# A change to a kernel

A Trainium2 kernel in raw Bass. Each change is traced through the code before it is run; then its result is given, and at the end why.

## The inputs

From the reference program:

~~~python
kernel_name = 'mk_xattn_ffn_d4_seqx_r8_1363f0'
~~~

The reference program's inputs, by name, type and shape:

~~~text
x: float32 [16, 128, 256]
ctx_2048: float32 [16, 128, 256]
mask_1xSxS2_ff0: float32 [1, 128, 128]
mask_BxS2_ff1: float32 [16, 128]
L0_xattn_Wq: float32 [256, 2048]
L0_xattn_bq: float32 [2048]
L0_xattn_Wk: float32 [256, 512]
L0_xattn_bk: float32 [512]
L0_xattn_Wv: float32 [256, 512]
L0_xattn_bv: float32 [512]
L0_xattn_Wo: float32 [2048, 256]
L0_xattn_qn_w: float32 [128]
L0_xattn_kn_w: float32 [128]
L0_ffn_w_gate: float32 [256, 1024]
L0_ffn_w_up: float32 [256, 1024]
L0_ffn_w_down: float32 [1024, 256]
L1_xattn_Wq: float32 [256, 256]
L1_xattn_bq: float32 [256]
L1_xattn_Wk: float32 [256, 256]
L1_xattn_bk: float32 [256]
L1_xattn_Wv: float32 [256, 256]
L1_xattn_bv: float32 [256]
L1_xattn_Wqf: float32 [64, 16]
L1_xattn_Wkf: float32 [64, 16]
L1_xattn_Wo: float32 [256, 256]
L1_xattn_bo: float32 [256]
L1_ffn_wg_router: float32 [32, 256]
L1_ffn_w_gate: float32 [32, 256, 176]
L1_ffn_w_up: float32 [32, 256, 176]
L1_ffn_w_down: float32 [32, 176, 256]
L1_ffn_ws_gate: float32 [256, 352]
L1_ffn_ws_up: float32 [256, 352]
L1_ffn_ws_down: float32 [352, 256]
L2_xattn_wq: float32 [256, 256]
L2_xattn_bq: float32 [256]
L2_xattn_wkv: float32 [512, 256]
L2_xattn_bkv: float32 [512]
L2_xattn_wp: float32 [256, 256]
L2_xattn_bp: float32 [256]
L2_ffn_w_gating: float32 [2, 256, 1024]
L2_ffn_w_linear: float32 [1024, 256]
L3_xattn_Wq: float32 [512, 256]
L3_xattn_Wk: float32 [256, 64]
L3_xattn_Wv: float32 [256, 64]
L3_xattn_Wsk: float32 [256, 64]
L3_xattn_Wsv: float32 [256, 64]
L3_xattn_Wo: float32 [256, 256]
L3_ffn_gate_w: float32 [1024, 256]
L3_ffn_gate_b: float32 [1024]
L3_ffn_val_w: float32 [1024, 256]
L3_ffn_val_b: float32 [1024]
L3_ffn_out_w: float32 [256, 1024]
L3_ffn_out_b: float32 [256]
~~~

## The kernel

This version passes the check below. Parts that the changes do not touch are left out, as marked.

~~~python
import concourse.bass as bass
from concourse import mybir
from contextlib import ExitStack
F32 = mybir.dt.float32
BF16 = mybir.dt.bfloat16
FP8 = mybir.dt.float8e4
I32 = mybir.dt.int32
U32 = mybir.dt.uint32
ALU = mybir.AluOpType
ACT = mybir.ActivationFunctionType
AX = mybir.AxisListType
B, S, H = 16, 128, 256
P = 128
T = B * S
# ... lines 15 to 17 left out
class Stage(ExitStack):
# ... lines 19 to 21 left out
    def __exit__(self, *error):
        if self.sems and error[0] is None:
# ... lines 24 to 34 left out
class Signal:
    def __init__(self, ctx, nc, name, per=1, credit=0):
        self.sem = ctx.enter_context(nc.semaphore(name))
        self.per, self.credit = per, credit
        if isinstance(ctx, Stage):
            ctx.sems.append(self.sem)
    def at(self, t, k=0):
        value = t * self.per + (self.credit + k + 1)
        assert not isinstance(value, int) or value > 0
        return value
def tile_cols(t, width, count=1):
    return bass.ds(t * width, width * count)
def layernorm(nc, mem, name, keep=False, loads=None):
    ctx = Stage(nc)
    with ctx:
        def sb(what, shape, dt=F32):
            return ctx.enter_context(nc.sbuf_tensor(f"{name}_{what}", shape, dt))
        mean, diff, var, rstd, shift = (sb(w, [P, B]) for w in ("mean", "diff", "var", "rstd", "shift"))
        xn = sb("xn", [P, 4, H])
        turned = [ctx.enter_context(nc.psum_tensor(f"{name}_turned{j}", [P, H], F32)) for j in range(4)]
# ... lines 55 to 61 left out
        with nc.Block() as block:
            @block.sync
            def _(sp):
                for target, source in loads[1] if loads else ():
                    sp.dma_start(target, source).then_inc(loads[0].sem, 16)
# ... lines 67 to 101 left out
            def _(act):
                act.sem_inc(moved.sem, 4)
                with act.Fori(0, B // 4) as t:
                    for j in range(4):
                        act.wait_ge(turn_done.sem, turn_done.at(t, j))
                        act.activation(mem.xnt[:, :, bass.ds((t * 4 + j) * P, P)],
                                       turned[j][:, :].rearrange("p (c s) -> p c s", c=HC), ACT.Copy).then_inc(moved.sem, 1)
def gqa_attention(nc, mem, load_first, load_behind, fill):
    NH, NKV, D = 16, 4, 128
    G = NH // NKV
    EPS = 1e-6
    ctx = Stage(nc)
    with ctx:
        def sb(what, shape, dt=F32):
            return ctx.enter_context(nc.sbuf_tensor(f"ga_{what}", shape, dt))
        def bank(what):
            return ctx.enter_context(nc.psum_tensor(f"ga_{what}", [P, 512], F32))
# ... lines 119 to 121 left out
        xt, ct = sb("xt", [P, 2, HC, P]), sb("ct", [P, 2, HC, P])
# ... lines 123 to 125 left out
        q_tok = sb("q_tok", [P, 2, G * D])
        qt = sb("qt", [P, 2, G * P])
# ... lines 128 to 135 left out
        weight = sb("weight", [P, 1])
        proj = [bank(f"proj{j}") for j in range(2)]
        turned, turned_p, mixed, summed = bank("turned"), bank("turned_p"), bank("mixed"), bank("summed")
# ... lines 139 to 141 left out
        units = [(0,), (1,)] + [(t, t + 1) for t in range(2, B, 2)]
        unit_of = {t: u for u, tiles in enumerate(units) for t in tiles}
        unit_out = [turned_p[:, 0:H], turned_p[:, H:2 * H], mixed[:, :]] + [turned[:, :]] * 6
        unit_slot = {0: 3, 1: 4, 3: 5, 4: 6, 5: 7, 7: 8}
        row_turned, row_moved = Signal(ctx, nc, "ga_row_turned"), Signal(ctx, nc, "ga_row_moved")
        row_stat = Signal(ctx, nc, "ga_row_stat")
        staged = signal("staged", 2)
# ... lines 149 to 159 left out
        k_moved = signal("k_moved", 1)
        q_moved = signal("q_moved", NKV, 2)
# ... lines 162 to 171 left out
        summed_s = signal("summed", NKV, 4)
# ... lines 173 to 175 left out
        LAST = 2 * NKV - 1
        K_FIRST, Q_FIRST, V_FIRST = 1, 2, 3
        def number(n, last=False):
            b, g = divmod(n, NKV)
# ... lines 180 to 185 stand in the diff
            with engine.Fori(1, B // 2 - 1) as t:
                for n in range(LAST + 1):
                    slot(t, n, False, False)
            for n in range(LAST + 1):
                slot(B // 2 - 1, n, False, n > LAST - NKV)
        with nc.Block() as block:
# ... lines 192 to 196 left out
            def _(pool):
# ... lines 198 to 200 left out
                def stage(t, b):
                    pool.wait_ge(projected.sem, projected.at(t, 6 * (b - 1) + 2))
                    cols = bass.ds((t * 2 + b) * P, P)
                    pool.tensor_copy(ct[:, b % 2, :, :], mem.ctxt[:, :, cols]).then_inc(staged.sem, 1)
                    pool.tensor_copy(xt[:, b % 2, :, :], mem.xnt[:, :, cols]).then_inc(staged.sem, 1)
# ... lines 206 to 217 left out
                def root_rows(g):
                    first_norm.root(pool, g, g * GROUP, (g + 1) * GROUP)
                def slot(t, n, first, last):
                    b, g = divmod(n, NKV)
                    opening = isinstance(t, int) and t == 0
                    if g == 0 and not last:
                        if opening:
                            pool.wait_ge(row_moved.sem, row_moved.at(unit_of[b + 1]))
                        stage(t, b + 1)
                    if not first:
                        norm(t, n - 1)
                    if opening and n in (2, 4):
                        root_rows(1 + n // 2)
                    if g == 2 and not last:
                        root_k(t, b + 1)
                    if not (last and g == NKV - 1):
                        root_q(t, n + 1)
                    if opening and n == LAST:
# ... lines 236 to 247 stand in the diff
            def _(pe):
                for s in (projected, turn_k, turn_q, scored_s, turn_p, mixed_s, summed_s):
                    pe.sem_inc(s.sem, s.credit)
                pe.sem_inc(projected.sem, 1)
                def turn_rows(u):
                    tiles = units[u]
                    pe.wait_ge(first_norm.normed.sem, first_norm.normed.at(tiles[-1]))
                    for c in range(HC):
                        for k, t in enumerate(tiles):
                            place = c * len(tiles) + k
                            last = pe.transpose(unit_out[u][:, place * P:(place + 1) * P], xn[:, t % GROUP, c * P:(c + 1) * P], mem.ident[:, :])
                    last.then_inc(row_turned.sem, 1)
                def project(t, m, lhs, weight):
                    pe.wait_ge(tok.sem, tok.at(t, m - 2))
                    for c in range(HC):
                        last = pe.matmul(proj[m % 2][:, :], lhs[:, c, :], weight[:, c, :], start=(c == 0), stop=(c == HC - 1))
                    last.then_inc(projected.sem, 1)
                def project_vk(t, b, m):
# ... lines 266 to 275 stand in the diff
                        pe.wait_ge(mem.q_loaded[n].sem, 16 * 2)
                    project(t, number(n, last), xt[:, b % 2, :, :], w.wq[:, :, g * G * D:(g + 1) * G * D])
                def transpose_k(t, b):
                    pe.wait_ge(k_scaled.sem, k_scaled.at(t, b))
                    pe.wait_ge(q_moved.sem, q_moved.at(t, NKV * b - 1))
                    for h in range(NKV):
                        last = pe.transpose(turned[:, h * P:(h + 1) * P], k_rms[:, h * D:(h + 1) * D], mem.ident[:, :])
                    last.then_inc(turn_k.sem, 1)
# ... lines 284 to 295 stand in the diff
                    pe.wait_ge(q_moved.sem, q_moved.at(t, n))
                    pe.wait_ge(masked.sem, masked.at(t, n - 2))
                    for h in range(G):
                        last = pe.matmul(scored[n % 2][:, h * P:(h + 1) * P], qt[:, n % 2, h * P:(h + 1) * P], kt[:, b % 2, g, :],
                                         start=True, stop=True)
                    last.then_inc(scored_s.sem, 1)
                def transpose_prob(t, n):
                    pe.wait_ge(normed.sem, normed.at(t, n))
                    pe.wait_ge(p_moved.sem, p_moved.at(t, 2 * n - 1))
                    for h in range(G):
                        last = pe.transpose(turned_p[:, h * P:(h + 1) * P], prob[:, n % 2, h * P:(h + 1) * P], mem.ident[:, :])
                    last.then_inc(turn_p.sem, 1)
                def mix(t, n):
                    b, g = divmod(n, NKV)
                    pe.wait_ge(out_moved.sem, out_moved.at(t, n - 1))
                    for part in range(2):
                        cols = slice(part * 2 * P, (part + 1) * 2 * P)
                        pe.wait_ge(p_moved.sem, p_moved.at(t, 2 * n + part))
                        last = pe.matmul(mixed[:, cols], v[:, b % 2, g * D:(g + 1) * D], prob_t[:, cols], start=True, stop=True)
                    last.then_inc(mixed_s.sem, 1)
                def sum_out(t, n):
                    b, g = divmod(n, NKV)
                    if isinstance(t, int) and t == 0 and n == 0:
# ... lines 319 to 322 left out
                    for h in range(g * G, (g + 1) * G):
                        last = pe.matmul(summed[:, 0:H], out_t[:, h, :], w.wo[:, h, :], start=(h == 0), stop=(h == NH - 1))
                    last.then_inc(summed_s.sem, 1)
                def slot(t, n, first, last):
                    b, g = divmod(n, NKV)
# ... lines 328 to 335 stand in the diff
                        sum_out(t, n - 2)
                    if not first:
                        transpose_prob(t, n - 1)
                    if more:
                        transpose_q(t, n + 1, last and g == NKV - 2)
                    if not first:
                        mix(t, n - 1)
# ... lines 343 to 364 stand in the diff
                sum_out(t, LAST - 1)
                mix(t, LAST)
                sum_out(t, LAST)
            @block.vector
            def _(dve):
                for s in (tok, k_scaled, q_moved, masked, inverted, p_moved, added):
                    dve.sem_inc(s.sem, s.credit)
# ... lines 372 to 382 stand in the diff
                    first_norm.shifts(dve, g, g * GROUP, (g + 1) * GROUP)
                def bias(t, m, out, row):
                    dve.wait_ge(projected.sem, projected.at(t, m))
                    dve.tensor_tensor(out, proj[m % 2][:, :], row, ALU.add).then_inc(tok.sem, 1)
                def bias_q(t, n, last=False):
# ... lines 388 to 390 left out
                    if isinstance(t, int) and t == 0 and n < NKV:
                        dve.wait_ge(mem.q_loaded[n].sem, 16 * 2)
                    bias(t, number_in(t, n, last), q_tok[:, n % 2, :], w.bq[:, g * G * D:(g + 1) * G * D])
                def bias_vk(t, b, m):
# ... lines 395 to 398 left out
                    bias(t, m + 1, k_tok[:, :], w.bk[:, :])
                def mean_k(t, b):
                    dve.wait_ge(squared_k.sem, squared_k.at(t, b))
                    dve.tensor_scalar(k_sum[:, :], k_sum[:, :], 1.0 / D, EPS, ALU.mult, ALU.add).then_inc(meaned_k.sem, 1)
                def scale_k(t, b):
                    dve.wait_ge(rooted_k.sem, rooted_k.at(t, b))
                    dve.wait_ge(turn_k.sem, turn_k.at(t, b - 1))
                    dve.tensor_tensor(k_rms[:, :].rearrange("p (h d) -> p h d", h=NKV), k_tok[:, :].rearrange("p (h d) -> p h d", h=NKV),
                                      k_inv[:, :].unsqueeze(2).to_broadcast([P, NKV, D]), ALU.mult).then_inc(k_scaled.sem, 1)
                def mean_q(t, n):
                    dve.wait_ge(squared_q.sem, squared_q.at(t, n))
                    dve.tensor_scalar(q_sum[:, n % 2, :], q_sum[:, n % 2, :], 1.0, D * EPS, ALU.mult, ALU.add).then_inc(meaned_q.sem, 1)
# ... lines 411 to 417 stand in the diff
                    dve.wait_ge(exped.sem, exped.at(t, n - 2))
                    for h in range(G):
                        part = slice(h * P, (h + 1) * P)
# ... lines 421 to 436 left out
                def add(t, b):
                    row = mem.x_tile(t * 2 + b)
                    dve.wait_ge(summed_s.sem, summed_s.at(t, NKV * b + NKV - 1))
                    dve.tensor_tensor(row, row, summed[:, 0:H], ALU.add).then_inc(added.sem, 1)
                    dve.wait_ge(added.sem, added.at(t, b))
                    dve.bn_stats(mem.stats_tile(t * 2 + b), row).then_inc(stat.sem, 1)
                def slot(t, n, first, last):
                    b, g = divmod(n, NKV)
                    early = isinstance(t, int) and t == 0
                    more = not (last and g == NKV - 1)
# ... lines 447 to 453 stand in the diff
                    if g == 2 and not last:
                        mean_k(t, b + 1)
                    if not first:
# ... lines 457 to 462 left out
                        bias_vk(t, b + 1, 6 * (b + 1))
                    if g == 1 and not (early and b == 0):
                        add(t, b - 1)
# ... lines 466 to 486 stand in the diff
                move_prob(t, LAST)
                add(t, 1)
            @block.scalar
            def _(act):
# ... lines 491 to 494 left out
                def norm_rows(u):
                    for t in units[u]:
                        if t >= GROUP:
                            act.wait_ge(row_turned.sem, row_turned.at(unit_of[t - GROUP]))
                        first_norm.norm(act, t, t // GROUP)
                def move_rows(u):
                    tiles = units[u]
                    act.wait_ge(row_turned.sem, row_turned.at(u))
                    act.activation(mem.xnt[:, :, tiles[0] * P:(tiles[-1] + 1) * P],
                                   unit_out[u].rearrange("p (c s) -> p c s", c=HC), ACT.Copy).then_inc(row_moved.sem, 1)
# ... lines 505 to 518 left out
                def move_k(t, b):
                    act.wait_ge(turn_k.sem, turn_k.at(t, b))
                    act.wait_ge(scored_s.sem, scored_s.at(t, NKV * (b - 2) + NKV - 1))
                    act.activation(kt[:, b % 2, :, :].rearrange("p h k -> p (h k)"), turned[:, :], ACT.Copy, scale=weight[:, 0:1]).then_inc(k_moved.sem, 1)
                def exps(t, n):
# ... lines 524 to 526 left out
                    for h in range(G):
                        part = slice(h * P, (h + 1) * P)
                        last = act.activation(prob[:, n % 2, part], score[:, n % 2, part], ACT.Exp, bias=neg_max[:, n % 2, h:h + 1],
# ... lines 530 to 536 left out
                def slot(t, n, first, last):
                    b, g = divmod(n, NKV)
                    early = isinstance(t, int) and t == 0
                    if early and n - 1 in unit_slot:
                        move_rows(unit_slot[n - 1])
# ... lines 542 to 551 stand in the diff
                        move_k(t, b + 1)
                    if early and n == LAST:
                        move_rows(unit_slot[n])
                norm_rows(0)
                move_rows(0)
                norm_rows(1)
                norm_rows(2)
# ... lines 559 to 567 stand in the diff
    I = 1024
    N2 = I // 2
    Q = I // 4
    ctx = Stage(nc)
    with ctx:
        def sb(what, shape, dt=F32):
            return ctx.enter_context(nc.sbuf_tensor(f"sf_{what}", shape, dt))
        def bank(what):
            return ctx.enter_context(nc.psum_tensor(f"sf_{what}", [P, 512], F32))
# ... lines 577 to 579 left out
        xt = sb("xt", [P, HC, P])
# ... lines 581 to 591 left out
        turned = [bank(f"turned{j}") for j in range(2)]
        down = bank("down")
        staged = signal("staged")
# ... lines 595 to 606 left out
        with nc.Block() as block:
            @block.gpsimd
            def _(pool):
                with pool.Fori(0, B) as t:
                    pool.wait_ge(gated.sem, gated.at(t, -1))
                    pool.tensor_copy(xt[:, :, :], mem.xnt[:, :, bass.ds(t * P, P)]).then_inc(staged.sem, 1)
            @block.tensor
            def _(pe):
# ... lines 615 to 617 left out
                def gate_up(t):
                    pe.wait_ge(staged.sem, staged.at(t))
# ... lines 620 to 646 left out
            def _(act):
# ... lines 648 to 658 left out
                def move(t):
                    act.wait_ge(downed.sem, downed.at(t, -1))
                    for n in range(2):
                        act.wait_ge(turn.sem, turn.at(t, n))
                        act.activation(ht[:, 4 * n:4 * n + 4, :].rearrange("p c s -> p (c s)"), turned[n][:, :], ACT.Copy).then_inc(moved.sem, 1)
# ... lines 664 to 723 left out
NE, TOPK, FE, FS = 32, 6, 176, 352
# ... lines 725 to 728 left out
SLOT_TILES = T * TOPK // P + NE
DROPPED = 4 * SLOTS
PACKED = HC * 2 * FE + 2 * H
# ... lines 732 to 735 left out
SUMS = 2
# ... lines 737 to 748 left out
        self.tensor, self.at = tensor, 0
# ... lines 750 to 764 left out
class Router:
# ... lines 766 to 770 left out
        self.mem = mem
# ... lines 772 to 777 left out
        self.picks, self.before = sb("picks", [P, B, NE], BF16), sb("before", [P, B + 1, NE], BF16)
# ... lines 779 to 794 left out
        self.turned, self.moved = signal("turned"), signal("moved")
        self.logged, self.softened, self.exped = signal("logged"), signal("softened"), signal("exped")
        self.picked, self.ranked, self.lated, self.placed = signal("picked"), signal("ranked"), signal("lated"), signal("placed")
        self.counted, self.owned, self.spread, self.listed = signal("counted"), signal("owned"), signal("spread"), signal("listed")
# ... lines 799 to 838 left out
    def turn(self, pe, n):
# ... lines 840 to 847 left out
        last.then_inc(self.turned.sem, 1)
    def move(self, act, n):
        act.wait_ge(self.turned.sem, self.turned.at(n))
# ... lines 851 to 965 left out
def linear_attention(nc, mem, router):
    NH, D, F = 16, 16, 64
    TG = GROUP
    GT = TG * P
    D1 = D + 1
    FC = NH * F // P
    G = GROUPS
    ctx = Stage(nc)
    with ctx:
        def sb(what, shape, dt=F32):
            return ctx.enter_context(nc.sbuf_tensor(f"la_{what}", shape, dt))
        def bank(what):
            return ctx.enter_context(nc.psum_tensor(f"la_{what}", [P, 512], F32))
# ... lines 979 to 981 left out
        qt, kt = sb("qt", [P, HC, GT]), sb("kt", [P, HC, GT])
# ... lines 983 to 993 left out
        value, pair, mix, turned = bank("value"), bank("pair"), bank("mix"), bank("turned")
        router.pairs, router.scores = bank("route"), bank("scores")
        NP = 2 * HC + FC
        ready, staged = signal("ready"), signal("staged")
# ... lines 998 to 1002 left out
        turn, t_moved, summed = signal("turn"), signal("t_moved"), signal("summed")
# ... lines 1004 to 1008 left out
        with nc.Block() as block:
# ... lines 1010 to 1030 left out
            def _(pe):
# ... lines 1032 to 1034 left out
                def project(t, n, pairs):
                    behind(pe, moved, t * NP + n - 2)
                    if n < 2:
                        behind(pe, masked, 2 * TG * t - 2 + n)
                    for c, (lhs, rhs) in enumerate(pairs):
                        last = pe.matmul(proj[n % 2][:, :], lhs, rhs, start=(c == 0), stop=(c == len(pairs) - 1))
                    last.then_inc(projected.sem, 1)
# ... lines 1042 to 1113 left out
            def _(act):
                for t in range(G):
                    g = t - 1
                    for n in range(NP):
                        act.wait_ge(projected.sem, projected.at(t * NP + n))
                        if n < 2 * HC:
                            out, bias = ((qt, w.bq), (kt, w.bk))[n // HC]
# ... lines 1121 to 1204 left out
def moe(nc, mem, A, router, norm):
    KC = -(-FS // P)
    REST = FS - (KC - 1) * P
    EC = 2
    LAST = SLOT_TILES - 1
    AHEAD = 2
    ctx = Stage(nc)
    with ctx:
        def sb(what, shape, dt=F32):
            return ctx.enter_context(nc.sbuf_tensor(f"moe_{what}", shape, dt))
        def bank(what):
            return ctx.enter_context(nc.psum_tensor(f"moe_{what}", [P, 512], F32))
# ... lines 1217 to 1226 left out
        loads = [(w.sg[:, :, :], part(A["L1_ffn_ws_gate"])), (w.su[:, :, :], part(A["L1_ffn_ws_up"]))]
        for c in range(0, FS, P):
            rows = min(P, FS - c)
# ... lines 1230 to 1234 left out
        early = Arena(places[:, AHEAD * PACKED:])
# ... lines 1236 to 1242 left out
        wq, wp = (scratch.take([P, HC * H]).rearrange("p (c n) -> p c n", c=HC) for _ in range(2))
# ... lines 1244 to 1247 left out
        xt = sb("xt", [P, 2, HC, P])
# ... lines 1249 to 1251 left out
        turned, down, pairs, scores = bank("turned"), bank("down"), bank("pairs"), bank("scores")
# ... lines 1253 to 1284 left out
        keyed, k_moved = signal("keyed"), signal("k_moved")
# ... lines 1286 to 1300 left out
        with nc.Block() as block:
# ... lines 1302 to 1377 left out
            def _(pe):
                def gate_up(u):
                    g, k = divmod(u, KC)
                    rows = P if k < KC - 1 else REST
# ... lines 1382 to 1387 left out
                def go_down(t):
# ... lines 1389 to 1392 left out
                    for k in range(KC):
                        rows = P if k < KC - 1 else REST
# ... lines 1395 to 1498 left out
            def _(act):
                def silu(u):
                    rows = P if u % KC < KC - 1 else REST
# ... lines 1502 to 1555 left out
            def _(dve):
                def multiply(u):
                    rows = P if u % KC < KC - 1 else REST
# ... lines 1559 to 1649 left out
class RowsNorm:
    def __init__(self, nc, ctx, name, mem, sb, rows, out, values):
        self.mem, self.rows, self.out, self.values = mem, rows, out, values
# ... lines 1653 to 1679 left out
    def norm(self, act, t, n):
        act.wait_ge(self.shifted.sem, self.shifted.at(n))
        act.activation(self.rows(t // GROUP)[:, t % GROUP, :], self.mem.x[:, t, :], ACT.Identity,
                       bias=self.shift[:, t:t + 1], scale=self.rstd[:, t:t + 1]).then_inc(self.normed.sem, 1)
# ... lines 1684 to 1701 left out
        act.activation(row, row, ACT.Identity, bias=bias, scale=self.scale[:, t:t + 1]).then_inc(self.lifted.sem, 1)
# ... lines 1703 to 1715 left out
        self.pairs, self.ident, self.loaded, self.turned = pairs, mem.ident, loaded, turned
# ... lines 1717 to 1751 left out
def cross_attention(nc, mem, norm):
    NH, D = 16, 16
# ... lines 1754 to 1756 left out
    G = GROUPS
    LASTB = B - 1
    ctx = Stage(nc)
    with ctx:
# ... lines 1761 to 1769 left out
        qt = sb("qt", [P, HC, T])
        own8, own = sb("own8", [P, 2 * UH]), sb("own", [P, UH])
        kd = sb("kd", [P, 2, HC, UH, P])
        top, bias = sb("top", [P, U, UH]), sb("bias", [P, U, UH])
# ... lines 1774 to 1779 left out
        turned = [bank(f"turned{j}") for j in range(2)]
# ... lines 1781 to 1784 left out
        projected, q_moved = signal("projected"), signal("q_moved")
        spread, scored, topped = signal("spread"), signal("scored"), signal("topped")
# ... lines 1787 to 1793 left out
        with nc.Block() as block:
# ... lines 1795 to 1815 left out
            def _(pe):
# ... lines 1817 to 1824 left out
                def project(g):
                    pe.wait_ge(moved_x.sem, moved_x.at(2 * g + 1))
                    for m in range(HC):
                        behind(pe, q_moved, HC * (g - 1) + m)
                        for c in range(HC):
                            last = pe.matmul(query[m][:, :], w.wqt[:, c, m * P:(m + 1) * P], xg[:, g % 2, c, :], start=(c == 0), stop=(c == HC - 1))
                        last.then_inc(projected.sem, 1)
                def scores(t, c):
# ... lines 1833 to 1835 left out
                    for half in range(2):
                        k = 2 * c + half
                        rows = slice(half * SPLIT, (half + 1) * SPLIT)
# ... lines 1839 to 1975 left out
            def _(dve):
# ... lines 1977 to 1990 left out
                def round_mixed(t):
                    sums = od[:, :].rearrange("p (h d) -> p h d", h=NH)
# ... lines 1993 to 2045 left out
        self.loaded, self.loads = loaded, loads
# ... lines 2047 to 2073 left out
def gelu_ffn(nc, mem):
# ... lines 2075 to 2080 left out
    G = B // TG
# ... lines 2082 to 2084 left out
    ctx = Stage(nc)
    with ctx:
        def sb(what, shape, dt=BF16):
            return ctx.enter_context(nc.sbuf_tensor(f"gf_{what}", shape, dt))
        def bank(what, banks=1):
            return ctx.enter_context(nc.psum_tensor(f"gf_{what}", [P, banks, 512], F32))
# ... lines 2091 to 2301 left out
def window_projections(nc, mem):
    TG = 4
    GT = TG * P
    NP = 4
    ctx = Stage(nc)
    with ctx:
        def sb(what, shape, dt=F32):
            return ctx.enter_context(nc.sbuf_tensor(f"wp_{what}", shape, dt))
        def bank(what):
            return ctx.enter_context(nc.psum_tensor(f"wp_{what}", [P, 512], F32))
# ... lines 2312 to 2320 left out
        staged = signal("staged", 2 * TG)
# ... lines 2322 to 2410 left out
def window_attention(nc, mem, norm):
    U = NB
    QUAD = 4
# ... lines 2414 to 2419 left out
    ctx = Stage(nc)
    with ctx:
        def sb(what, shape, dt=F32):
            return ctx.enter_context(nc.sbuf_tensor(f"wa_{what}", shape, dt))
        def bank(what):
            return ctx.enter_context(nc.psum_tensor(f"wa_{what}", [P, 512], F32))
# ... lines 2426 to 2441 left out
        turned = [bank(f"turned{j}") for j in range(2)]
# ... lines 2443 to 2465 left out
        with nc.Block() as block:
            @block.gpsimd
            def _(pool):
                pool.memset(v[:, :, :, WV:], 0.0).then_inc(padded.sem, 1)
                def spread(t, j, c):
                    if c == 0:
                        pool.wait_ge(scored.sem, scored.at(t, (j - 2) * U + U - 1))
                    query = w.q[:, c, bass.ds((t * 2 + j) * S, S)].rearrange("p (i q) -> p i q", q=QB).unsqueeze(2).to_broadcast([P, NB, 4, QB])
                    own = w.own[:, :].unsqueeze(1).unsqueeze(3).to_broadcast([P, NB, 4, QB])
                    pool.tensor_tensor(qd[:, j % 2, :, c * (P // 2):(c + 1) * (P // 2)].rearrange("p i (m q) -> p i m q", q=QB),
                                       query, own, ALU.mult).then_inc(made.sem, 1)
# ... lines 2477 to 2501 left out
            def _(pe):
# ... lines 2503 to 2505 left out
                def scores(t, j, k):
# ... lines 2507 to 2511 left out
                    for x in range(QUAD):
                        for r in (first, first + 1):
                            kv_half, pair = divmod(r, 2)
                            rows = slice((2 * pair + kv_half) * 32, (2 * pair + kv_half + 1) * 32)
# ... lines 2516 to 2649 left out
            def _(dve):
# ... lines 2651 to 2661 left out
                def normalize(t, j, u):
# ... lines 2663 to 2665 left out
                    sums = back[:, :].rearrange("p (x k d) -> p x k d", x=QUAD, k=4)
# ... lines 2667 to 2711 left out
            def _(sp):
# ... lines 2713 to 2720 left out
                def realign(t, j):
                    start = sp.snap((t * 2 + j) * (P * H))
                    rows = mem.mixed.rearrange("t n -> (t n)")[bass.ds(start, P * H)].rearrange("(t n) -> t n", n=H)
# ... lines 2724 to 2741 left out
class TernaryWeights:
    def __init__(self, nc, ctx, name, matrices, loaded, low, total):
        def sb(what, shape, dt=F32):
            return ctx.enter_context(nc.sbuf_tensor(f"{name}_{what}", shape, dt))
        M = len(matrices)
        self.matrices, self.loaded = matrices, loaded
        self.sums, self.ones = sb("sums", [P, M]), sb("ones", [P, P])
# ... lines 2749 to 2753 left out
        self.summed = Signal(ctx, nc, f"{name}_summed")
    def scalar(self, act, ident):
        act.activation(self.ones[:, :], ident[:, :], ACT.Identity, scale=0.0, bias=1.0).then_inc(self.ones_set.sem, 1)
    def tensor(self, pe):
        pe.wait_ge(self.ones_set.sem, 1)
        pe.wait_ge(self.step.sem, len(self.matrices))
        pe.matmul(self.total[:, 0:len(self.matrices)], self.ones[:, :], self.sums[:, :], start=True, stop=True).then_inc(self.summed.sem, 1)
    def sums_of(self, dve):
        dve.wait_ge(self.loaded.sem, 16 * len(self.matrices))
        for i, (source, _, _) in enumerate(self.matrices):
            dve.tensor_reduce(self.sums[:, i:i + 1], source, AX.X, ALU.add, apply_absolute_value=True).then_inc(self.step.sem, 1)
    def means(self, dve):
        step, M = self.step, len(self.matrices)
        dve.wait_ge(self.summed.sem, 1)
# ... lines 2768 to 2781 left out
def ternary_ffn(nc, mem, out, stored, norm):
    F = 1024
    FC = F // P
    HALF = 512
    ctx = Stage(nc)
    with ctx:
        def sb(what, shape, dt=F32):
            return ctx.enter_context(nc.sbuf_tensor(f"tf_{what}", shape, dt))
        def bank(what, dt=F32):
            return ctx.enter_context(nc.psum_tensor(f"tf_{what}", [P, 2048 // (2 if dt == BF16 else 4)], dt))
# ... lines 2792 to 2802 left out
        turned, down, turned_in = bank("turned", BF16), bank("down"), bank("turned_in", BF16)
# ... lines 2804 to 2810 left out
        spread = signal("spread")
# ... lines 2812 to 2820 left out
        with nc.Block() as block:
# ... lines 2822 to 2870 left out
            def _(act):
# ... lines 2872 to 2876 left out
                def round_product(n):
                    act.wait_ge(per_made.sem, per_made.at(n))
                    act.activation(shifted[:, :], prod[:, :], ACT.Identity, bias=up_by[:, 0:1], scale=per[:, n % 2:n % 2 + 1]).then_inc(lifted.sem, 1)
                    behind(act, turn, n - 1)
                    act.wait_ge(lifted.sem, lifted.at(n))
                    act.activation(rounded[:, :], shifted[:, :], ACT.Identity, bias=down_by[:, 0:1]).then_inc(rounded_s.sem, 1)
                def move(n):
                    act.wait_ge(turn.sem, turn.at(n))
                    behind(act, downed, n - 1)
                    act.activation(ht[:, :, :].rearrange("p c s -> p (c s)"), turned[:, :], ACT.Copy).then_inc(moved.sem, 1)
                def move_rows(g):
                    act.wait_ge(turned_rows.sem, turned_rows.at(g))
                    act.activation(mem.xnt16[:, :, g * GROUP * P:(g + 1) * GROUP * P], turned_in[:, 0:HC * GROUP * P].rearrange("p (c s) -> p c s", c=HC), ACT.Copy).then_inc(rows_moved.sem, 1)
# ... lines 2890 to 2911 left out
            def _(dve):
                def spread_scales(g):
                    cols = slice(g * GROUP, (g + 1) * GROUP)
                    dve.wait_ge(norm.scaled.sem, norm.scaled.at(g))
                    for scale, mean_of in ((scale_g, w.mean_g), (scale_v, w.mean_v)):
                        dve.tensor_scalar(scale[:, cols], mem.x_step[:, cols], mean_of[:, 0:1], None, ALU.mult).then_inc(spread.sem, 1)
                def halves(n, target, banks, scale, bias, made, done, read):
                    dve.wait_ge(spread.sem, spread.at(2 * (n // GROUP) + 1))
                    for h in range(2):
# ... lines 2921 to 2923 left out
                        dve.scalar_tensor_tensor(target[:, cols], banks[h][:, :], scale[:, n:n + 1], bias[:, cols], ALU.mult, ALU.add).then_inc(done.sem, 1)
# ... lines 2925 to 2927 left out
                def measure(n):
                    j = slice(n % 2, n % 2 + 1)
                    def step(k, ins):
                        ins.then_inc(chain.sem, 1)
                        dve.wait_ge(chain.sem, chain.at(2 * n + k))
                    dve.wait_ge(silued.sem, silued.at(2 * n + 1))
                    dve.wait_ge(val_made.sem, val_made.at(2 * n + 1))
                    behind(dve, lifted, n - 1)
                    dve.tensor_tensor(prod[:, :], val[:, :], gate[:, :], ALU.mult).then_inc(multiplied.sem, 1)
                    dve.wait_ge(multiplied.sem, multiplied.at(n))
                    step(0, dve.tensor_reduce(far[:, j], prod[:, :], AX.X, ALU.max, apply_absolute_value=True))
                    behind(dve, added, n - 2)
                    step(1, dve.tensor_scalar(size[:, j], far[:, j], 1e-5, 1.0 / 127.0, ALU.max, ALU.mult))
                    dve.reciprocal(per[:, j], size[:, j]).then_inc(per_made.sem, 1)
                    dve.tensor_scalar(scale_o[:, j], size[:, j], w.mean_o[:, 0:1], None, ALU.mult).then_inc(scaled.sem, 1)
# ... lines 2943 to 2983 left out
def hold_weights(nc, mem, scope):
    def sb(name, shape, dt=F32):
        return scope.enter_context(nc.sbuf_tensor(name, shape, dt))
    mem.qa = w = Memory()
    w.wqt, w.wpt = sb("qa_wqt", [P, HC, H]), sb("qa_wpt", [P, HC, H])
    w.wk, w.wv = sb("qa_wk", [P, HC, H]), sb("qa_wv", [P, HC, H])
    w.bq, w.bk = sb("qa_bq", [P, HC]), sb("qa_bk", [P, HC])
    w.bv, w.bp = sb("qa_bv", [P, H]), sb("qa_bp", [P, H])
    mem.gf = w = Memory()
    w.wg, w.wd = sb("gf_wg", [P, 2, HC, 1024], BF16), sb("gf_wd", [P, 8, H], BF16)
    mem.tf = w = Memory()
# ... lines 2995 to 3000 left out
    mem.wa = w = Memory()
    w.wq, w.wo = sb("wq", [P, 2 * HC, H]), sb("wo", [P, HC, H])
    w.wk, w.wsk, w.wv, w.wsv = sb("wk", [P, HC, P]), sb("wsk", [P, HC, P]), sb("wv", [P, HC, WK * WD]), sb("wsv", [P, HC, WK * WD])
# ... lines 3004 to 3008 left out
def layer3_attention(nc, mem, A, norm):
    ctx = Stage(nc)
    with ctx:
        def sb(name, shape, dt=F32):
            return ctx.enter_context(nc.sbuf_tensor(f"wa_{name}", shape, dt))
# ... lines 3014 to 3019 left out
def layer3_ffn(nc, mem, A, out, stored, norm):
    ctx = Stage(nc)
    with ctx:
        def sb(name, shape, dt=F32):
            return ctx.enter_context(nc.sbuf_tensor(f"tf_{name}", shape, dt))
        w = mem.tf
        mem.xnt16 = sb("xnt16", [P, HC, T], BF16)
        w.bv, w.bo = sb("bv", [P, 1024]), sb("bo", [P, H])
        ternary_ffn(nc, mem, out, stored, norm)
def load_first(sp, mem, A):
    g, x = mem.ga, A["x"].rearrange("b s h -> s b h")
    ctx_t, wq = (A[name].rearrange("(c p) n -> p c n", p=P) for name in ("ctx_t", "L0_xattn_Wq"))
    first = GROUP * P
    def rows(k):
        sp.dma_start(mem.x[:, k * GROUP:(k + 1) * GROUP, :], x[:, k * GROUP:(k + 1) * GROUP, :]).then_inc(mem.x_loaded[k].sem, 16)
    def queries(k):
        cols = slice(k * 512, (k + 1) * 512)
        sp.dma_start(g.wq[:, :, cols], wq[:, :, cols]).then_inc(mem.q_loaded[k].sem, 16)
        sp.dma_start(g.bq[:, cols], A["L0_xattn_bq"][:, cols]).then_inc(mem.q_loaded[k].sem, 16)
# ... lines 3039 to 3051 stand in the diff
    queries(3)
    sp.dma_start(g.wo[:, :, :], A["L0_xattn_Wo"].rearrange("(c p) n -> p c n", p=P)).then_inc(mem.wo_loaded.sem, 16)
    rows(3)
    sp.dma_start(mem.ctxt[:, :, first:T], ctx_t[:, :, first:T]).then_inc(mem.ctx_loaded.sem, 16)
def fill_constants(pool, mem, zeros_set):
    pool.memset(mem.half[:, :], -0.5).then_inc(mem.half_set.sem, 1)
    pool.memset(mem.ident[:, :], 0.0).then_inc(mem.ident_set.sem, 1)
    pool.wait_ge(mem.half_set.sem, 1)
    pool.wait_ge(mem.ident_set.sem, 1)
    pool.affine_select(out=mem.ident[:, :], in_=mem.ident[:, :], compare_op=ALU.not_equal, fill=1.0,
# ... lines 3062 to 3067 left out
def load_behind(sp, mem, A, zeros_set):
# ... lines 3069 to 3071 left out
    mem.sf_loads = 3
    loads = [(dst[:, :, :], A[f"L1_xattn_W{x}"].rearrange("(c p) n -> p c n", p=P))
# ... lines 3074 to 3077 left out
    for r in range(8):
        rows, cols = slice(r * 16, (r + 1) * 16), slice(r * 64, (r + 1) * 64)
# ... lines 3080 to 3082 left out
    mem.la_loads = len(loads)
# ... lines 3084 to 3092 left out
    mem.zero_loads = len(fills)
def program(nc, A, out):
    ctx = ExitStack()
    mem = Memory()
    with ctx:
        def sb(name, shape, dt=F32, scope=ctx):
            return scope.enter_context(nc.sbuf_tensor(name, shape, dt))
        mem.x = sb("x", [P, B, H])
        mem.xnt = sb("xnt", [P, HC, T])
        mem.ctxt = sb("ctxt", [P, HC, T])
        mem.stats = sb("stats", [P, B, 6])
        mem.x_step = sb("x_step", [P, B])
        mem.ident = sb("ident", [P, P])
        mem.ident16 = sb("ident16", [P, P], BF16)
        mem.half = sb("half", [P, 16])
        mem.early = sb("early", [P, EARLY])
        mem.values = mem.early[:, 0:VALUES]
        mem.xn = mem.values[:, 0:B * XW].rearrange("p (t n) -> p t n", t=B)
        mem.ternary_biases = [A[f"L3_ffn_{x}_b"] for x in ("gate", "val", "out")]
        mem.tf_loaded = Signal(ctx, nc, "tf_loaded")
        mem.ternary_sources = [A[f"L3_ffn_{x}_w"] for x in ("gate", "val", "out")]
# ... lines 3114 to 3119 stand in the diff
        stored = Signal(ctx, nc, "stored")
        mem.slot_x = nc.dram_tensor("slot_x", (SLOTS + P, XW), F32, kind="Internal").ap()
        mem.sums = [nc.dram_tensor(f"expert_sums{a}", (T + P, H), F32, kind="Internal").ap() for a in range(SUMS)]
        mem.v_ctx = nc.dram_tensor("v_ctx", (W_CTX + T, WV), F32, kind="Internal").ap()
        mem.v_own = nc.dram_tensor("v_own", (W_OWN + T, WV), F32, kind="Internal").ap()
        mem.mixed = nc.dram_tensor("mixed", (T, H), F32, kind="Internal").ap()
        mem.scattered = [Signal(ctx, nc, f"scattered{j}") for j in range(SCATTERS)]
        mem.summed = [Signal(ctx, nc, f"summed{j}") for j in range(RING)]
        mem.slots_zeroed = Signal(ctx, nc, "slots_zeroed")
        zeros_set = Signal(ctx, nc, "zeros_set")
        w0 = ExitStack()
        mem.la = g = Memory()
        g.wq, g.wk, g.wv, g.wo = (sb(f"la_w{x}", [P, HC, H], F32, w0) for x in "qkvo")
        g.fq, g.fk = sb("la_fq", [P, 512], F32, w0), sb("la_fk", [P, 512], F32, w0)
        g.bq, g.bk = sb("la_bq", [P, HC], F32, w0), sb("la_bk", [P, HC], F32, w0)
        g.bv, g.bo = sb("la_bv", [P, H], F32, w0), sb("la_bo", [P, H], F32, w0)
        g.mask = sb("la_mask", [P, B], F32, w0)
        mem.la_loaded = Signal(ctx, nc, "la_loaded")
        mem.la_zeroed = Signal(ctx, nc, "la_zeroed")
        mem.zeros = sb("zeros", [P, 8, XW], F32, w0)
        mem.ga = g = Memory()
        first = Arena(mem.early)
        g.wq, g.wk, g.wv = first.shaped([P, HC, 2048]), first.shaped([P, HC, 512]), first.shaped([P, HC, 512])
        g.wo, g.mask = sb("ga_wo", [P, 16, H], F32, w0), sb("ga_mask", [P, P], F32, w0)
        g.bq, g.bk, g.bv = first.shaped([P, 2048]), sb("ga_bk", [P, 512], F32, w0), sb("ga_bv", [P, 512], F32, w0)
        g.qn, g.kn = sb("ga_qn", [P, 1], F32, w0), sb("ga_kn", [P, 1], F32, w0)
        mem.sf = g = Memory()
        g.wg, g.wu = sb("sf_wg", [P, HC, 1024], F32, w0), sb("sf_wu", [P, HC, 1024], F32, w0)
        g.wd = sb("sf_wd", [P, 8, H], F32, w0)
        mem.sf_loaded = Signal(ctx, nc, "sf_loaded")
# ... lines 3150 to 3157 left out
        mem.moe = Memory()
        mem.moe.wr, mem.moe.wr_source = free.shaped([P, HC, NE]), A["L1_ffn_wg_router"].rearrange("(c p) n -> p c n", p=P)
# ... lines 3160 to 3171 left out
        mem.wa_loaded = Signal(ctx, nc, "wa_loaded")
        mem.wa_loads = len(l3x_loads)
        layernorm(nc, mem, "ln5", loads=(mem.wa_loaded, l3x_loads))
        gelu_ffn(nc, mem)
        last = Stage(nc)
# ... lines 3177 to 3180 left out
        mem.tf.bg = end.shaped([P, 1024])
# ... lines 3182 to 3250 left out
~~~

## The check

Each version is built for the chip and then run in the instruction-level simulator with its race detector on. The run must end, and the outputs must be finite and agree with the reference within bounds. A version can fail by a data race, a semaphore race, a deadlock, NaN or inf, wrong values, a read of memory that it has not written, or a refusal by the build. The simulator fills memory that was never written with NaN and refuses most reads of bytes that still belong to an earlier tile. The race detector takes semaphore waits and drains, with what follows from them, as order. Queue order serves between TensorE's matmuls and transposes, except in the row-tile case below; on another engine it does not order a compute instruction's write after an earlier compute instruction's read, whatever the distance. It also counts as data races, when nothing orders them, two engines on one PSUM bank and 32-partition quadrant, reads included; two matmuls from different row tiles of one tiling mode into one bank and quadrant; and two Pool instructions in which different Q7 cores both read or both write the same 16 partitions, the cores being counted from each operand's start partition. A wait on an engine's compute instruction covers its earlier compute instructions. Most reads of SBUF or PSUM bytes last written under another tensor's name are refused, padding included.

## Change 1, to the kernel above

~~~diff
--- before.py
+++ after.py
@@ -180,6 +180,8 @@
             return 6 * b + 3 + g if g < NKV - 1 else 6 * (b + 1) + (0 if last else 2)
         def number_in(t, n, last=False):
             return Q_FIRST if isinstance(t, int) and t == 0 and n == 0 else number(n, last)
+        def queries_in(t, n):
+            return summed if isinstance(t, int) and t == 0 and n == 0 else turned
         def passes(engine, slot):
             for n in range(LAST + 1):
                 slot(0, n, n == 0, False)
@@ -236,12 +238,12 @@
                         pool.wait_ge(row_moved.sem, row_moved.at(len(units) - 1))
                         pool.wait_ge(mem.ctx_loaded.sem, 16)
                 root_rows(0)
-                pool.wait_ge(mem.k_loaded.sem, 16 * 3)
+                pool.wait_ge(mem.k_loaded.sem, 16 * 2)
                 pool.wait_ge(row_moved.sem, row_moved.at(0))
                 stage(0, 0)
                 root_k(0, 0)
+                root_rows(1)
                 root_q(0, 0)
-                root_rows(1)
                 passes(pool, slot)
                 norm(B // 2 - 1, LAST)
             @block.tensor
@@ -266,10 +268,9 @@
                     pe.wait_ge(staged.sem, staged.at(t, 2 * b + 1))
                     project(t, m, ct[:, b % 2, :, :], w.wv)
                     project(t, m + 1, ct[:, b % 2, :, :], w.wk)
-                def project_first(m, lhs, weight, arrived, loads, stage):
+                def project_first(m, lhs, weight, arrived, loads):
                     pe.wait_ge(arrived.sem, 16 * loads)
-                    pe.wait_ge(staged.sem, staged.at(0, stage))
-                    project(0, m, lhs[:, 0, :, :], weight)
+                    project(0, m, lhs, weight)
                 def project_q(t, n, last=False):
                     b, g = divmod(n, NKV)
                     if isinstance(t, int) and t == 0 and n < NKV:
@@ -284,12 +285,18 @@
                 def transpose_q(t, n, last_q=False):
                     b, g = divmod(n, NKV)
                     pe.wait_ge(tok.sem, tok.at(t, number_in(t, n, last_q)))
-                    if g == 0:
-                        pe.wait_ge(k_moved.sem, k_moved.at(t, b))
-                    else:
-                        pe.wait_ge(q_moved.sem, q_moved.at(t, n - 1))
+                    out = queries_in(t, n)
+                    if out is turned:
+                        if g == 0:
+                            pe.wait_ge(k_moved.sem, k_moved.at(t, b))
+                        else:
+                            pe.wait_ge(q_moved.sem, q_moved.at(t, n - 1))
+                        if isinstance(t, int) and t == 0 and n - 2 in unit_slot:
+                            pe.wait_ge(row_moved.sem, row_moved.at(unit_slot[n - 2]))
+                        if n == 1 and not isinstance(t, int):
+                            pe.wait_ge(row_moved.sem, row_moved.at(len(units) - 1))
                     for h in range(G):
-                        last = pe.transpose(turned[:, h * P:(h + 1) * P], q_tok[:, n % 2, h * D:(h + 1) * D], mem.ident[:, :])
+                        last = pe.transpose(out[:, h * P:(h + 1) * P], q_tok[:, n % 2, h * D:(h + 1) * D], mem.ident[:, :])
                     last.then_inc(turn_q.sem, 1)
                 def scores(t, n):
                     b, g = divmod(n, NKV)
@@ -328,8 +335,8 @@
                     early = isinstance(t, int) and t == 0
                     more = not (last and g == NKV - 1)
                     scores(t, n)
-                    if early and n - 1 in unit_slot:
-                        pe.wait_ge(row_moved.sem, row_moved.at(unit_slot[n - 1]))
+                    if early and n == 1:
+                        pe.wait_ge(row_moved.sem, row_moved.at(2))
                     if more:
                         project_q(t, n + 1, last and g == NKV - 2)
                     if not (early and n < 2):
@@ -343,22 +350,21 @@
                     if early and n in unit_slot:
                         pe.wait_ge(q_moved.sem, q_moved.at(t, n + 1))
                         turn_rows(unit_slot[n])
-                    if early and n == LAST:
-                        pe.wait_ge(row_moved.sem, row_moved.at(unit_slot[n]))
                     if g == 1 and not last:
                         project_vk(t, b + 1, 6 * (b + 1))
                     if g == 2 and not last:
                         transpose_k(t, b + 1)
                 pe.wait_ge(mem.ident_set.sem, 2)
+                project_first(K_FIRST, mem.ctxt[:, :, 0:P], w.wk, mem.k_loaded, 2)
                 turn_rows(0)
-                project_first(K_FIRST, ct, w.wk, mem.k_loaded, 3, 0)
-                project_first(Q_FIRST, xt, w.wq[:, :, 0:G * D], mem.q_loaded[0], 2, 1)
+                pe.wait_ge(row_moved.sem, row_moved.at(0))
+                project_first(Q_FIRST, mem.xnt[:, :, 0:P], w.wq[:, :, 0:G * D], mem.q_loaded[0], 2)
                 turn_rows(1)
                 turn_rows(2)
-                project_first(V_FIRST, ct, w.wv, mem.v_loaded, 2, 0)
+                transpose_q(0, 0)
                 transpose_k(0, 0)
-                transpose_q(0, 0)
-                pe.wait_ge(row_moved.sem, row_moved.at(2))
+                project_first(V_FIRST, mem.ctxt[:, :, 0:P], w.wv, mem.v_loaded, 2)
+                pe.wait_ge(k_moved.sem, k_moved.at(0, 0))
                 passes(pe, slot)
                 t = B // 2 - 1
                 transpose_prob(t, LAST)
@@ -372,11 +378,12 @@
                 dve.sem_inc(tok.sem, 1)
                 dve.wait_ge(mem.ident_set.sem, 2)
                 dve.tensor_copy(mem.ident16[:, :], mem.ident[:, :])
-                def measure(g):
+                def sums(g):
                     dve.wait_ge(mem.x_loaded[g].sem, 16)
                     for t in range(g * GROUP, (g + 1) * GROUP):
                         last = dve.bn_stats(mem.stats[:, t, :], mem.x[:, t, :])
                     last.then_inc(row_stat.sem, 1)
+                def spread(g):
                     dve.wait_ge(row_stat.sem, row_stat.at(g))
                     first_norm.variance(dve, g * GROUP, (g + 1) * GROUP)
                 def shift_rows(g):
@@ -411,7 +418,7 @@
                 def move_q(t, n):
                     dve.wait_ge(turn_q.sem, turn_q.at(t, n))
                     dve.wait_ge(scored_s.sem, scored_s.at(t, n - 2))
-                    dve.tensor_copy(qt[:, n % 2, :], turned[:, :]).then_inc(q_moved.sem, 1)
+                    dve.tensor_copy(qt[:, n % 2, :], queries_in(t, n)[:, :]).then_inc(q_moved.sem, 1)
                 def mask(t, n):
                     dve.wait_ge(scored_s.sem, scored_s.at(t, n))
                     dve.wait_ge(rooted_q.sem, rooted_q.at(t, n))
@@ -447,7 +454,7 @@
                     if not first:
                         finish(t, n - 1)
                     mask(t, n)
-                    if early and n in (0, 2, 4):
+                    if early and n in (2, 4):
                         shift_rows(1 + n // 2)
                     if more:
                         bias_q(t, n + 1, last and g == NKV - 2)
@@ -466,21 +473,25 @@
                     if more:
                         mean_q(t, n + 1)
                     if early and n in (1, 3):
-                        measure(2 + n // 2)
-                measure(0)
+                        sums(2 + n // 2)
+                        spread(2 + n // 2)
+                sums(0)
+                spread(0)
                 shift_rows(0)
-                dve.wait_ge(mem.k_loaded.sem, 16 * 3)
+                dve.wait_ge(mem.bk_loaded.sem, 16)
                 bias(0, K_FIRST, k_tok[:, :], w.bk[:, :])
+                sums(1)
+                mean_k(0, 0)
+                spread(1)
                 bias_q(0, 0)
-                mean_k(0, 0)
                 scale_k(0, 0)
-                dve.wait_ge(mem.v_loaded.sem, 16 * 2)
-                bias(0, V_FIRST, v[:, 0, :], w.bv[:, :])
                 dve.wait_ge(mem.small_loaded.sem, 16 * 3)
                 dve.tensor_tensor(weight[:, :], w.qn[:, :], w.kn[:, :], ALU.mult).then_inc(ready.sem, 1)
                 mean_q(0, 0)
                 move_q(0, 0)
-                measure(1)
+                shift_rows(1)
+                dve.wait_ge(mem.v_loaded.sem, 16 * 2)
+                bias(0, V_FIRST, v[:, 0, :], w.bv[:, :])
                 passes(dve, slot)
                 t = B // 2 - 1
                 finish(t, LAST)
@@ -542,10 +553,10 @@
                     exps(t, n)
                     if not (last and g == NKV - 1):
                         squares_q(t, n + 1, last and g == NKV - 2)
-                    if early and n in unit_slot:
-                        norm_rows(unit_slot[n])
                     if not first:
                         move_out(t, n - 1)
+                    if early and n + 1 in unit_slot:
+                        norm_rows(unit_slot[n + 1])
                     if g == 1 and not last:
                         squares_k(t, b + 1, 6 * (b + 1) + 1)
                     if g == 2 and not last:
@@ -559,9 +570,10 @@
                 squares_k(0, 0, K_FIRST)
                 move_rows(1)
                 squares_q(0, 0)
-                move_rows(2)
                 act.wait_ge(ready.sem, 1)
                 move_k(0, 0)
+                move_rows(2)
+                norm_rows(3)
                 passes(act, slot)
                 move_out(B // 2 - 1, LAST)
 def sparse_ffn(nc, mem):
@@ -3039,13 +3051,13 @@
     rows(0)
     sp.dma_start(mem.ctxt[:, :, 0:first], ctx_t[:, :, 0:first]).then_inc(mem.k_loaded.sem, 16)
     sp.dma_start(g.wk[:, :, :], A["L0_xattn_Wk"].rearrange("(c p) n -> p c n", p=P)).then_inc(mem.k_loaded.sem, 16)
-    sp.dma_start(g.bk[:, :], A["L0_xattn_bk"]).then_inc(mem.k_loaded.sem, 16)
+    sp.dma_start(g.bk[:, :], A["L0_xattn_bk"]).then_inc(mem.bk_loaded.sem, 16)
     queries(0)
+    rows(1)
     sp.dma_start(g.wv[:, :, :], A["L0_xattn_Wv"].rearrange("(c p) n -> p c n", p=P)).then_inc(mem.v_loaded.sem, 16)
     sp.dma_start(g.bv[:, :], A["L0_xattn_bv"]).then_inc(mem.v_loaded.sem, 16)
     for dst, src in ((g.mask, A["mask_1xSxS2_ff0"][0]), (g.qn, A["L0_xattn_qn_w"]), (g.kn, A["L0_xattn_kn_w"])):
         sp.dma_start(dst[:, :], src).then_inc(mem.small_loaded.sem, 16)
-    rows(1)
     queries(1)
     queries(2)
     rows(2)
@@ -3114,6 +3126,7 @@
         mem.x_loaded = [Signal(ctx, nc, f"x_loaded{g}") for g in range(GROUPS)]
         mem.ident_set, mem.half_set = Signal(ctx, nc, "ident_set"), Signal(ctx, nc, "half_set")
         mem.ctx_loaded = Signal(ctx, nc, "ctx_loaded")
+        mem.bk_loaded = Signal(ctx, nc, "bk_loaded")
         mem.k_loaded, mem.v_loaded = Signal(ctx, nc, "k_loaded"), Signal(ctx, nc, "v_loaded")
         mem.q_loaded = [Signal(ctx, nc, f"q_loaded{g}") for g in range(4)]
         mem.small_loaded, mem.wo_loaded = Signal(ctx, nc, "small_loaded"), Signal(ctx, nc, "wo_loaded")
~~~

### Trace

1. The hunks in order.
- `queries_in`: PSUM bank `summed` for t=0, n=0, otherwise `turned`.
- Pool: `k_loaded` wait 48 becomes 32; `root_rows(1)` moves before `root_q(0, 0)`.
- `project_first`: drops the `staged` wait and takes `lhs` whole.
- `transpose_q`: writes `out`; gains two `row_moved` waits for `turned`; has no `k_moved` wait for (0,0).
- PE `slot`: the `row_moved` wait at the top becomes a wait for unit 2 at n=1; the wait at `n == LAST` goes.
- PE prologue: reordered; reads `mem.ctxt` and `mem.xnt` directly; ends on a `k_moved` wait.
- DVE: `measure` splits into `sums` and `spread`; `move_q` reads `queries_in`; `shift_rows(1)` moves to the prologue; the prologue is reordered; the `bk_loaded` wait is new.
- ACT: `norm_rows` runs one slot earlier; `move_k(0, 0)` precedes `move_rows(2)`; `norm_rows(3)` joins the prologue.
- Loads: `bk` goes on the new `bk_loaded`; `rows(1)` is issued earlier.

2. Load counts. `k_loaded` now gets two DMAs, `ctxt[:, :, 0:first]` and `wk`, for a total of 32. PE and Pool wait for the full 32. `bk_loaded` gets 16, and DVE waits for 16 before `bias(0, K_FIRST, ...)`. `x_loaded[1]` has its own semaphore, waited in `sums(1)`. Every wait is at the final count.

3. Direct reads by PE. `mem.ctxt[:, :, 0:P]` lies inside `0:first` and is covered by `k_loaded` at 32; the V projection follows that wait on the same queue. `mem.xnt[:, :, 0:P]` is written by `move_rows(0)`, and PE waits `row_moved.at(0)` = 1 first. `lhs[:, c, :]` is [128, 128] fp32 in SBUF, a legal operand. The projections keep the order K, Q, V (m = 1, 2, 3, banks 1, 0, 1). V waits `tok.at(0, 1)`, the K bias, before it reuses `proj[1]`.

4. Are `ct` and `xt` slot 0 safe without the `staged` wait? `project_q(0, 1)` reads `xt[:, 0]`, which `stage(0, 0)` writes. `transpose_k(0, 0)` waits `k_scaled`; `scale_k` waits `rooted_k`, which by its name comes from `root_k(0, 0)`, issued on Pool after `stage(0, 0)`. A wait on an engine's compute instruction covers its earlier compute instructions, so the copies are ordered before slot 0. `ct` slot 0 is now unread at t=0 and is rewritten by `stage(0, 2)` on Pool after Pool waits on `projected` increments that follow this same chain. The body of `root_k` is left out.

5. Bank `summed`. `transpose_q(0, 0)` writes all 512 columns, and `move_q(0, 0)` reads them after `turn_q`. The next writer is `sum_out(0, 0)` at slot 2. `scores(0, 0)` waits `q_moved.at(0, 0)` long before, so the DVE read is finished. The first matmul has `start=(h == 0)`, which overwrites the transposed data in columns `0:H`.

6. Bank `turned` in the prologue. `transpose_k(0, 0)` writes it and `move_k(0, 0)` reads it after `turn_k`. `pe.wait_ge(k_moved.sem, k_moved.at(0, 0))` precedes `scores(0, 0)`, which reads `kt`, and also `transpose_q(0, 1)`, which overwrites `turned`. Both hazards close on that line.

7. Banks `turned_p` and `mixed`. Units 0 and 1 use `turned_p`, unit 2 uses `mixed`. `turn_rows(1)` writes the bank that `move_rows(0)` reads, after the `row_moved.at(0)` wait. The next writers are `transpose_prob(0, 0)` and `mix(0, 0)` in slot 1, behind `row_moved.at(2)` = 3. That value covers units 0 to 2.

8. `turned` in the early slots. Slot n in {0, 1, 3, 4, 5, 7} runs `turn_rows(unit_slot[n])` after `q_moved.at(0, n + 1)`. The next writer is `transpose_q(0, n + 2)`, whose test `n - 2 in unit_slot` yields: argument 2 waits unit 3, 3 waits unit 4, 5 waits unit 5, 6 waits unit 6, 7 waits unit 7. `transpose_k(0, 1)` in slot 2 and `transpose_k(0, 2)` in slot 6 come in slots with no `turn_rows` and wait `q_moved.at(0, 3)` and `q_moved.at(0, 7)`. `transpose_q(0, 8)` in slot 7 waits `k_moved.at(0, 2)`. Unit 8 is written at the end of slot 7. The next writer is `transpose_q(t, 1)` in the first `Fori` trip, where `t` is not an int, so it waits `row_moved.at(8)` = 9. In trips 2 to 6 that wait is already met, and the last pass t=7 needs none.

9. Do the dropped top-of-slot waits also guard `xnt`? Pool reads `xnt` in `stage` behind its own waits: `row_moved.at(unit_of[b + 1])` for tiles 1 and 2, and `row_moved.at(len(units) - 1)` at LAST. These lines stand unchanged.

10. Earlier `norm_rows`. Unit 3 (tiles 4, 5) is now normed in the prologue, unit 4 in slot 0, 5 in slot 2, 6 in slot 3, 7 in slot 4, 8 in slot 6. Each waits `row_turned.at(unit_of[t - GROUP])` before reusing an `xn` row, taking GROUP as 4 from the four row groups. Can this deadlock? Unit 4 needs unit 2, turned in the prologue. Unit 5 in ACT slot 2 needs unit 3, turned in PE slot 0. Unit 6 in slot 3 needs unit 4, turned in PE slot 1. Unit 7 in slot 4 needs unit 5, turned in PE slot 3, which waits for the norm of ACT slot 2. Unit 8 in slot 6 needs unit 6, turned in PE slot 4. Every need lies in an earlier slot.

11. Shifts for those norms. Group 1 comes from `shift_rows(1)` in the DVE prologue, which needs `root_rows(1)` and in turn `spread(1)`. Pool's order is `root_k`, `root_rows(1)`, `root_q`; DVE issues `mean_k`, `spread(1)`, later `mean_q`, in matching order. Group 2 is shifted in DVE slot 2 after `mask(0, 2)` and needed in ACT slot 2 after `squares_q(0, 3)`. Pool slot 2 runs `norm(0, 1)` and then `root_rows(2)`; `spread(2)` came in DVE slot 1, and `rooted_q` for n=2 came in Pool slot 1. Nothing there waits on the end of ACT slot 2. Group 3 is shifted in DVE slot 4 and first needed by unit 7 in ACT slot 4, by the same chain.

12. Prologue cycle test. PE `transpose_q(0, 0)` needs `bias_q(0, 0)`, which needs only the Q projection. `transpose_k` needs `scale_k`, which needs `squares_k`, `mean_k` and `root_k`; ACT reaches `squares_k` after `norm_rows(2)`, which needs group 0 alone. `move_k` needs `ready`, raised by DVE after `scale_k`. The V bias needs the V projection, which follows `transpose_k`. The `tok` increments stay in the order K, Q, V. No cycle forms.

13. The moved V bias. `v[:, 0]` is read by `mix(0, 0)` in slot 1 behind `p_moved`, a later DVE increment, so the write is covered. `project_q(0, 2)` has m=5, bank 1, and waits `tok.at(0, 3)`, the V bias. `project_q(0, 1)` has m=4, bank 0, and waits the Q bias.

14. Reused statistics. `spread(1)` now runs earlier in the prologue; `norm` indexes `rstd` and `shift` by `t`, so the groups use separate columns. `variance`, `root` and `shifts` are left out, and any shared scratch in them cannot be checked.

15. No printed line leaves a hazard open or closes a cycle. The riskiest new access is the overwrite of `turned` after unit 8, closed by the `row_moved.at(len(units) - 1)` wait in `transpose_q`, followed by the `xt` read that rests on the chain through `rooted_k`. The version should pass.

Verdict before the run: it passes the check (chance of passing: 77 in 100).

### Result

The version passed the check. It also gave the right result on a Trainium2 chip.

## Why change 1 passed

A near version failed with a data race:

~~~text
RaceCondition: Single-core race (core 0)
READ(ga_kt) without proper synchronization with prior op WRITE(ga_kt) which is Activation instruction #17, but this READ is only synchronized with Activation instructions through #16.
Prior Instruction I-2308 : ACT Activation wait:S[ga_scored]>=4 out=[dt.float32@ga_kt_set:[[1024, 128], [1, 512]]] in=[dt.float32@ga_turned_set:[[512, 128], [1, 512]], 0, dt.float32@ga_weight_set:[[1, 128], [1, 1]], 0] func=ActivationFunctionType.Copy  update:S[ga_k_moved]++1
[cut]
~~~

From that version to this one:

~~~diff
--- before.py
+++ after.py
@@ -336,4 +336,6 @@
                     more = not (last and g == NKV - 1)
                     scores(t, n)
+                    if early and n == 1:
+                        pe.wait_ge(row_moved.sem, row_moved.at(2))
                     if more:
                         project_q(t, n + 1, last and g == NKV - 2)
@@ -360,8 +362,8 @@
                 turn_rows(1)
                 turn_rows(2)
-                project_first(V_FIRST, mem.ctxt[:, :, 0:P], w.wv, mem.v_loaded, 2)
                 transpose_q(0, 0)
                 transpose_k(0, 0)
-                pe.wait_ge(row_moved.sem, row_moved.at(2))
+                project_first(V_FIRST, mem.ctxt[:, :, 0:P], w.wv, mem.v_loaded, 2)
+                pe.wait_ge(k_moved.sem, k_moved.at(0, 0))
                 passes(pe, slot)
                 t = B // 2 - 1
@@ -484,11 +486,11 @@
                 bias_q(0, 0)
                 scale_k(0, 0)
+                dve.wait_ge(mem.small_loaded.sem, 16 * 3)
+                dve.tensor_tensor(weight[:, :], w.qn[:, :], w.kn[:, :], ALU.mult).then_inc(ready.sem, 1)
                 mean_q(0, 0)
+                move_q(0, 0)
+                shift_rows(1)
                 dve.wait_ge(mem.v_loaded.sem, 16 * 2)
                 bias(0, V_FIRST, v[:, 0, :], w.bv[:, :])
-                dve.wait_ge(mem.small_loaded.sem, 16 * 3)
-                dve.tensor_tensor(weight[:, :], w.qn[:, :], w.kn[:, :], ALU.mult).then_inc(ready.sem, 1)
-                shift_rows(1)
-                move_q(0, 0)
                 passes(dve, slot)
                 t = B // 2 - 1
@@ -569,7 +571,7 @@
                 move_rows(1)
                 squares_q(0, 0)
-                move_rows(2)
                 act.wait_ge(ready.sem, 1)
                 move_k(0, 0)
+                move_rows(2)
                 norm_rows(3)
                 passes(act, slot)
~~~

The weak place is the first read of `kt`. In the old kernel `transpose_q(0, 0)` waited `k_moved.at(t, b)` under `if g == 0`, which also ordered `scores(0, 0)` after `move_k(0, 0)`. With `queries_in` sending that transpose to `summed`, the block under `if out is turned` is skipped, and the wait goes with it. `pe.wait_ge(k_moved.sem, k_moved.at(0, 0))` before `passes(pe, slot)` restores it.

The near version ended the PE prologue on `row_moved.at(2)`, while ACT ran `move_rows(2)` before `move_k(0, 0)`. The message names the write: I-2308, a Copy from `ga_turned` to `ga_kt` that increments `ga_k_moved`. Its wait `ga_scored>=4` fits only b=0. `at(0, -5)` equals credit − 4 and must be positive, so b=1 would wait for at least 5. The read is ordered through Activation #16, likely `move_rows(2)`, and the write is #17. The reader is likely the matmul in `scores(0, 0)`.

The rule comes from the check and the message: a wait on an engine's compute instruction covers that instruction and the engine's earlier compute instructions, not later ones. The Trainium skill, "Trainium Architecture — The Big Picture", agrees that engines synchronize only through semaphores. Placing `move_k(0, 0)` before `move_rows(2)` in the near version, with its `row_moved.at(2)` wait kept, would likely also close the race (not run).

The trace in hindsight. The forecast was right. Step 6 decided it: the `k_moved.at(0, 0)` wait orders the `kt` read, the hazard the near version hit. Step 15 ranked two other accesses as riskier.

Step 4, "`ct` slot 0 is now unread at t=0": `project_vk(0, 2)` in slot 5 reads it after `stage(0, 2)`; only the copy of `stage(0, 0)` is unread. Step 12, "needs only the Q projection": `bias_q(0, 0)` also waits `q_loaded[0]` at 32 and queues behind `mean_k(0, 0)`.

Step 4 rested on the left-out `root_k`, steps 10 and 11 on the guess GROUP = 4, step 14 on left-out bodies. The pass shows no detected race or deadlock there.

To carry over. When a change moves an instruction to another PSUM bank and skips the wait that guarded the old bank, list every later read or write on that engine that the wait also ordered, here the read of `kt` in `scores` and the overwrite of `turned` in `transpose_q(0, 1)`. A wait on the producer engine serves only if it names the write or an instruction after it.
